# A change to a kernel

A Trainium2 kernel in raw Bass. Each change is traced through the code before it is run; then its result is given, and at the end why.

## The inputs

From the reference program:

~~~python
kernel_name = 'mk_vit_tower_cls_d2_tok_img768_r4_572872'
~~~

The reference program's inputs, by name, type and shape:

~~~text
x: float32 [32, 3, 112, 112]
cls_tok: float32 [1, 1, 192]
L0_tok_W: float32 [192, 768]
L0_attn_V_w: float32 [16, 192]
L0_attn_U_w: float32 [192, 16]
L0_attn_E1_w: float32 [64, 192]
L0_attn_E1_b: float32 [64]
L0_attn_E2_w: float32 [3, 64]
L0_attn_E2_b: float32 [3]
L0_attn_a_base: float32 [192]
L0_attn_a_delta: float32 [192]
L0_attn_C_w: float32 [192, 192]
L0_attn_G_w: float32 [192, 192]
L0_attn_G_b: float32 [192]
L0_ffn_Wg: float32 [192, 8]
L0_ffn_W1: float32 [8, 192, 768]
L0_ffn_b1: float32 [8, 768]
L0_ffn_W2: float32 [8, 768, 192]
L0_ffn_b2: float32 [8, 192]
L1_attn_Wqr: float32 [192, 192]
L1_attn_Wqi: float32 [192, 192]
L1_attn_Wkr: float32 [192, 192]
L1_attn_Wki: float32 [192, 192]
L1_attn_Wv: float32 [192, 192]
L1_ffn_enc_w: float32 [192, 64]
L1_ffn_enc_b: float32 [64]
L1_ffn_sw_w: float32 [64, 8]
L1_ffn_sw_b: float32 [8]
L1_ffn_w1: float32 [8, 192, 64]
L1_ffn_b1: float32 [8, 64]
L1_ffn_w2: float32 [8, 64, 192]
L1_ffn_b2: float32 [8, 192]
~~~

## The kernel

This version passes the check below. Parts that the changes do not touch are left out, as marked.

~~~python
from contextlib import ExitStack
import concourse.bass as bass
from concourse import mybir
ALU = mybir.AluOpType
ACT = mybir.ActivationFunctionType
AX = mybir.AxisListType
F32 = mybir.dt.float32
I32 = mybir.dt.int32
P = 128
B, T, D = 32, 50, 192
FG = 96
HALF = 64
CB = 8
CT = CB * T
CW = CB * HALF
TILES = CB // 2
CHUNKS = B // CB
NT = B // 2
PAIRS = NT // 2
RING = 4
PW = 2 * P
KC = 6
E = 8
HID = 768
HC = HID // P
RE = 64
R1 = 64
HEADS, DH = 12, 16
HG = 3
EPS = 1e-5
HW = 2 * T
# ... lines 32 to 39 left out
ROW = D + 2
Y_ROWS = NT * P
SKIP = float(1 << 20)
SBUF_START = 16512
TIE = -2.0 ** -25
OFF = 1e18
FAR = 1e38
def build(nc, A, out):
    with ExitStack() as ctx:
        here = [SBUF_START]
        def sb(name, shape, dt=F32):
            size = 4
            for n in shape[1:]:
                size *= n
            t = nc.alloc_sbuf_tensor_at(name, shape, dt, offset=here[0])
            here[0] += -(-size // 32) * 32
            return t
        def sem(name):
            return ctx.enter_context(nc.semaphore(name))
        def seqs(ap):
            return ap.rearrange("p (s t) -> p s t", t=HALF)[:, :, 0:T]
        def packed(ap):
            return ap.rearrange("p (s t) -> p s t", t=T)
        ps = ctx.enter_context(nc.psum_tensor("ps", [P, 8, 512], F32))
        w_tok = sb("w_tok", [P, KC, D])
# ... lines 65 to 71 stand in the diff
        tanh_delta = sb("tanh_delta", [FG, 2])
        half_e2_b = sb("half_e2_b", [FG, 2])
        lam_scale = sb("lam_scale", [FG, 2])
        lam_bias = sb("lam_bias", [FG, 2])
        lam_mid = sb("lam_mid", [FG, 2])
        c_w = sb("c_w", [FG, 2, D])
        g_w = sb("g_w", [FG + 1, 2, D])
        gate_w = sb("gate_w", [FG, 2, E])
        ident = sb("ident", [P, P])
        neg_half = sb("neg_half", [P, TILES])
        eps = sb("eps", [P, TILES])
        to_kk = sb("to_kk", [P, P])
        def two(name, shape, dt=F32):
            return [sb(f"{name}{u}", shape, dt) for u in range(2)]
        stats = [sb(f"stats{n}", [P, TILES, 6]) for n in range(4)]
        meanvar = [sb(f"meanvar{n}", [P, TILES, 2]) for n in range(4)]
        rstd = [sb(f"rstd{n}", [P, TILES]) for n in range(4)]
        x_tok = two("x_tok", [P, TILES, D])
        xT = two("xT", [FG + E, 2, CW])
        h = sb("h", [P, NT, D])
        ramp = sb("ramp", [P, TABLE])
        ramp_int = sb("ramp_int", [P, TABLE], I32)
        expert_rank = sb("expert_rank", [P, E])
        later = sb("later", [P, P])
# ... lines 96 to 116 left out
        rows = sb("rows", [P, 2, NT], I32)
# ... lines 118 to 120 left out
        second_part = sb("second_part", [P, 1])
        y_place = two("y_place", [P, 1])
        y_place_now = two("y_place_now", [P, 1], I32)
        is_second = two("is_second", [P, 1])
        all_gates = sb("all_gates", [P, NT, 2])
        counts = sb("counts", [P, E])
        steps128 = sb("steps128", [P, MOST_TILES])
        n_tiles = sb("n_tiles", [P, E])
        ones_e = sb("ones_e", [P, E])
        tiles_to = sb("tiles_to", [P, E])
        tile_expert = sb("tile_expert", [P, TABLE])
        tiles_behind = sb("tiles_behind", [P, TABLE])
        live = sb("live", [P, TABLE])
        tile_row = sb("tile_row", [P, TABLE])
        load_row = sb("load_row", [P, TABLE])
        tile_expert_int = sb("tile_expert_int", [P, TABLE], I32)
        load_row_int = sb("load_row_int", [P, TABLE], I32)
        next_row_int = sb("next_row_int", [P, E], I32)
        zeros = sb("zeros", [P, ROW])
        shared = here[0]
        patches = two("patches", [P, TILES, KC, P])
        def ring(name, shape):
            return [sb(f"{name}{n}", shape) for n in range(RING)]
# ... lines 144 to 150 stand in the diff
        gelu_y = ring("gelu_y", [P, 2, D])
        tanh_g = ring("tanh_g", [P, 2, D])
        x2_tok = ring("x2_tok", [P, 2, ROW])
        experts_at = here[0]
        w1_low = sb("w1_low", [P, E, HID])
        w1_high = sb("w1_high", [P, E, HID // 2])
        b1 = sb("b1", [P, E, HC])
        w2 = sb("w2", [P, E, HC * D])
        b2 = sb("b2", [P, E, D])
        here[0] = gelu_at
        over = sb("over", [P, E, MOST_TILES])
        behind = sb("behind", [P, TABLE, E - 1])
        here[0] = shared
        wq = sb("wq", [FG, 2, HG * P])
        wk = sb("wk", [FG, 2, HG * P])
        wv = sb("wv", [FG, 2, D])
        enc_w = sb("enc_w", [FG, 2, R1])
        enc_b = sb("enc_b", [R1, 1])
        sw_w = sb("sw_w", [R1 + 1, E])
        s_w1 = sb("s_w1", [FG + E, 2, E * R1])
        s_w2 = sb("s_w2", [P, 4, D])
        s_b2 = sb("s_b2", [FG + E, D])
        assert here[0] <= shared + 2 * 4 * KC * CW
# ... lines 174 to 267 left out
        kk_map_step = sem("kk_map_step")
# ... lines 269 to 326 left out
        tanh_done = sem("tanh_done")
        out_done = [sem("out_done0"), sem("out_done1")]
        FREE0, YS0, YSP0 = 2, 2, 2
        ROUTE_STEPS, ROW_STEPS = 10, 5
        ALL_SCATTERED = 16 * 4 * PAIRS // RING
        def pair_of(buffers, c):
            return buffers[c // 2 % 2][:, 2 * (c % 2):2 * (c % 2) + 2]
        def turned_pair(rows, c, g):
            return xT[c // 2 % 2][rows, g, PW * (c % 2):PW * (c % 2) + PW]
        def first_bank(c):
            return 2 + 2 * (c % 3)
        def second_bank(c):
            return 3 + 2 * (c % 3)
        def group(bank, g, width=PW):
            return ps[0:FG, bank, PW * g:PW * g + width]
        def both_groups(bank):
            return ps[0:FG, bank, :].rearrange("p (g s t) -> p g s t", g=2, t=HALF)[:, :, :, 0:T]
        def one_tile(bank, i):
            return ps[:, bank, D * i:D * i + D]
        def tile_pair(bank):
            return ps[:, bank, 0:2 * D].rearrange("p (i d) -> p i d", i=2)
        def repeat(ap, n):
            return bass.AP(ap.tensor, ap.offset, [list(ap.ap[0]), [0, n], *map(list, ap.ap[1:])])
# ... lines 350 to 356 stand in the diff
            (g_w[FG:FG + 1, 1, :], A["Gb"]), (gate_w[:, :, :], A["Wg"]),
        ]
# ... lines 359 to 365 stand in the diff
        LATE = 16 * (len(late_loads) + E)
        def tokv(slot, width=D):
            return ps[:, slot:slot + 2, 0:2 * width].rearrange("p b (i d) -> p b i d", i=2)
        def zero_tails(engine, experts):
            engine.wait_ge(next_rows_done, 1)
            for e in experts:
                row = engine.value_load(next_row_int[0:1, e:e + 1], min_val=0, max_val=NULL_ROW - P)
                engine.dma_start(xs_dram[bass.ds(row, P), :], zeros[:, :]).then_inc(
                    tails_zero if experts[0] == 0 else act_tails_zero, 16)
        with nc.Block() as block:
            @block.sync
            def _(sp):
                def load_patches(c):
                    sp.dma_start(pair_of(patches, c), A["patches"][:, 2 * c:2 * c + 2, :, :]).then_inc(patches_in[c % RING], 16)
                def load_expert(e):
                    sp.dma_start(w1_low[:, e, :], A["W1_low"][e]).then_inc(w_in, 16)
                    sp.dma_start(w1_high[:, e, :], A["W1_high"][e]).then_inc(w_in, 16)
                    sp.dma_start(w2[:, e, :], A["W2"][e]).then_inc(w_in, 16)
                    sp.dma_start(b2[:, e, :], A["b2"][e].to_broadcast([P, D])).then_inc(w_in, 16)
                def load_rows(v, row):
                    sp.dma_start(xs[v][:, 0:D], xs_dram[bass.ds(row, P), 0:D]).then_inc(xs_in, 16)
                    sp.dma_start(xs[v][:, D:D + HALF + 2], xs_dram[bass.ds(row, P), P:ROW]).then_inc(xs_in, 16)
                for part in range(2):
                    k = slice(KC // 2 * part, KC // 2 * part + KC // 2)
                    sp.dma_start(patches[0][:, 0, k, :], A["patches"][:, 0, k, :]).then_inc(first_load[part], 16)
                sp.dma_start(patches[0][:, 1, :, :], A["patches"][:, 1, :, :]).then_inc(second_in, 16)
                sp.wait_ge(cls_zero, 1)
                for row in (0, HALF):
                    sp.dma_start(cls[row:row + 1, :], A["cls"]).then_inc(cls_in, 16)
# ... lines 395 to 398 left out
                sp.dma_start(b1[:, :, :], A["b1"]).then_inc(w_in, 16)
# ... lines 400 to 405 left out
                sp.dma_start(xs_dram[NULL_ROW:NULL_ROW + P, :], zeros[:, :]).then_inc(null_zero, 16)
                sp.dma_start(ys_dram[:, :].rearrange("(s t) d -> s t d", t=HALF)[:, T:HALF, :],
                             repeat(zeros[0:2 * Y_ROWS // HALF, 0:D], HALF - T)).then_inc(null_zero, 16)
                sp.wait_ge(patch_done, PAIRS)
                for dst, src in late_loads:
                    sp.dma_start(dst, src).then_inc(late_in, 16)
# ... lines 412 to 422 left out
                for e in range(E):
                    sp.dma_start(s_w1[FG + e:FG + e + 1, 1, R1 * e:R1 * e + R1], A["s_b1"][e:e + 1, :]).then_inc(late_in, 16)
# ... lines 425 to 457 left out
                for u in range(2):
                    sp.wait_ge(out_done[u], 16 * CHUNKS)
            @block.gpsimd
            def _(pool):
                nc.gpsimd.memset(neg_half[:, :], -0.5)
                nc.gpsimd.memset(eps[:, :], EPS)
                nc.gpsimd.memset(ident[:, :], 0.0).then_inc(ident_step, 1)
                pool.wait_ge(ident_step, 1)
                nc.gpsimd.affine_select(out=ident[:, :], in_=ident[:, :], compare_op=ALU.not_equal, fill=1.0,
                                        base=0, pattern=[[-1, P]], channel_multiplier=1).then_inc(ident_step, 1)
                nc.gpsimd.iota(ramp_int[:, :], [[1, TABLE]], base=0, channel_multiplier=0).then_inc(ramp_done, 1)
                nc.gpsimd.iota(row_index_int[:, :], [[1, 1]], base=0, channel_multiplier=1).then_inc(ramp_done, 1)
                nc.gpsimd.memset(every[:, :], 1.0).then_inc(later_step, 1)
                pool.wait_ge(later_step, 1)
                nc.gpsimd.affine_select(out=later[:, :], in_=every[:, :], compare_op=ALU.is_gt, fill=0.0,
                                        base=0, pattern=[[1, P]], channel_multiplier=-1).then_inc(later_step, 1)
                halves = to_kk[:, :].rearrange("p (h two d) -> p h two d", h=4, two=2)
                nc.gpsimd.memset(to_kk[:, :], 0.0).then_inc(kk_map_step, 1)
                pool.wait_ge(kk_map_step, 1)
                nc.gpsimd.affine_select(out=halves[:, :, 0, :], in_=halves[:, :, 0, :], compare_op=ALU.not_equal,
                                        fill=-1.0, base=-DH, pattern=[[-2 * DH, 4], [-1, DH]],
                                        channel_multiplier=1).then_inc(kk_map_step, 1)
                pool.wait_ge(kk_map_step, 2)
# ... lines 481 to 486 stand in the diff
                    nc.gpsimd.tensor_tensor(root, variance, eps[:, 0:tiles], ALU.add).then_inc(added, 1)
                    pool.wait_ge(added, n)
                    nc.gpsimd.tensor_tensor(root, root, neg_half[:, 0:tiles], ALU.pow).then_inc(rooted_done, 1)
                def inverse_deviation(norm, c):
                    if norm < 2:
                        rooted(pair_of(meanvar[2 * norm:2 * norm + 2], c)[:, :, 1], pair_of(rstd[2 * norm:2 * norm + 2], c), c + 1,
                               var_done[norm], eps_added[norm], rstd_done[norm])
                    else:
                        rooted(meanvar[norm - 2][:, :, 1], rstd[norm - 2][:, :], c + 1,
                               var_done[norm], eps_added[norm], rstd_done[norm])
                def scatter(c):
                    pool.wait_ge(rows_done, c + 1)
                    for i in range(2):
                        for k in range(2):
                            nc.gpsimd.indirect_dma_start(
                                out=xs_dram[:, :],
                                out_offset=bass.IndirectOffsetOnAxis(ap=rows[:, k, 2 * c + i:2 * c + i + 1], axis=0),
                                in_=x2_tok[c % RING][:, i, :], in_offset=None, bounds_check=ROWS - 1,
                                oob_is_err=False).then_inc(scattered[c % RING], 16)
                inverse_deviation(0, 0)
                inverse_deviation(0, 1)
                for c in range(PAIRS):
                    if c + 2 < PAIRS:
# ... lines 510 to 519 left out
                for tt in range(MOE_TILES // 2):
                    for v in range(2):
                        pool.wait_ge(y_place_now_done, 2 * tt + v + 1)
                        pool.wait_ge(ys_done, YS0 + 2 * tt + v + 1)
                        nc.gpsimd.indirect_dma_start(
                            out=ys_dram[:, :], out_offset=bass.IndirectOffsetOnAxis(ap=y_place_now[v][:, 0:1], axis=0),
# ... lines 526 to 537 left out
            def _(pe):
# ... lines 539 to 558 left out
                        if c == 0 and i == 0 and k % (KC // 2) == 0:
                            pe.wait_ge(first_load[k // (KC // 2)], 32)
                        mm = pe.matmul(ps[:, c % 2, D * i:D * i + D], pair_of(patches, c)[:, i, k, :], w_tok[:, k, :],
                                       start=(k == 0), stop=(k == KC - 1))
                    if i:
                        mm.then_inc(patch_done, 1)
                def turn_embedded(c):
                    pe.wait_ge(x_done[0], c + 1)
                    if c >= 3:
                        pe.wait_ge(rows_done, c - 2)
                    for g in range(2):
                        for i in range(2):
                            mm = pe.transpose(group(first_bank(c), g)[:, P * i:P * i + P],
                                              pair_of(x_tok, c)[:, i, FG * g:FG * g + FG], ident[:, :])
                    mm.then_inc(xT_in_psum[0], 1)
                def encode(c):
                    pe.wait_ge(xT_done[0], c + 1)
                    if c >= 3:
                        pe.wait_ge(tanh_g_done, c - 2)
                    for g in range(2):
                        k = FG + g
                        mm = pe.matmul(ps[0:RE + 16, second_bank(c), 0:2 * HW], ev_w[0:k, g, :],
                                       seqs(turned_pair(slice(0, k), c, g)), start=(g == 0), stop=(g == 1))
                    mm.then_inc(ze_done, 1)
# ... lines 583 to 590 stand in the diff
                                       gelu_e[c % RING][:, :], start=True, stop=True)
                    mm.then_inc(bu_done, 1)
                def gate(c):
                    pe.wait_ge(tanh_alpha_done, c + 1)
                    for i in range(2):
                        for g in range(2):
                            mm = pe.matmul(one_tile(second_bank(c), i),
                                           turned_pair(slice(0, FG + g), c, g)[:, P * i:P * i + P], g_w[0:FG + g, g, :],
                                           start=(g == 0), stop=(g == 1))
                    mm.then_inc(gate_in_psum, 1)
                def read_state(c):
                    pe.wait_ge(scan_done, c + 1)
                    for i in range(2):
                        for g in range(2):
                            mm = pe.matmul(one_tile(first_bank(c), i), sT[c % RING][:, g, P * i:P * i + P], c_w[:, g, :],
                                           start=(g == 0), stop=(g == 1))
                    mm.then_inc(y_in_psum, 1)
                def turn_routed(c):
                    pe.wait_ge(x_done[1], c + 1)
                    for g in range(2):
                        for i in range(2):
                            mm = pe.transpose(group(first_bank(c), g)[:, P * i:P * i + P],
                                              x2_tok[c % RING][:, i, FG * g:FG * g + FG], ident[:, :])
                    mm.then_inc(xT_in_psum[1], 1)
                def gate_logits(c):
                    pe.wait_ge(xT_done[1], c + 1)
                    for i in range(2):
                        for g in range(2):
                            mm = pe.matmul(ps[:, first_bank(c), E * i:E * i + E], routedT[c % 2][:, g, P * i:P * i + P],
                                           gate_w[:, g, :], start=(g == 0), stop=(g == 1))
                    mm.then_inc(logits_in_psum, 1)
                def rank_choices(c):
                    dst = ps[:, first_bank(c), 64:64 + 3 * E]
                    pe.wait_ge(chosen_done, c + 1)
                    pe.matmul(dst, later[:, :], chosen[c][:, :, :].rearrange("p i e -> p (i e)"), start=True, stop=False)
                    for n in range(1, 3):
                        mm = pe.matmul(dst[:, E * n:], every[:, :],
                                       chosen[c][:, 0:3 - n, :].rearrange("p i e -> p (i e)"),
                                       start=False, stop=(n == 2))
                    mm.then_inc(ranks_in_psum, 1)
                for c in range(2):
                    for i in range(2):
                        embed(c, i)
                pe.wait_ge(ident_step, 2)
# ... lines 635 to 640 stand in the diff
                        read_state(c - 1)
                    encode(c)
                    if c + 2 < PAIRS:
                        embed(c + 2, 0)
                    elif c == PAIRS - 2:
                        pe.wait_ge(embedded, PAIRS)
                    if c + 2 >= PAIRS:
                        keep_awake(0, 2)
                    drive(c)
                    if c >= 2:
                        rank_choices(c - 2)
                    if c + 2 < PAIRS:
                        embed(c + 2, 1)
                    else:
                        keep_awake(0, 3)
                    if c:
                        turn_routed(c - 1)
                    gate(c)
                    if c:
                        gate_logits(c - 1)
                c = PAIRS - 1
                read_state(c)
                keep_awake(0, 1)
# ... lines 664 to 728 left out
                pe.wait_ge(kk_map_step, 3)
# ... lines 730 to 735 left out
                def queries_keys(c, groups):
                    for j in groups:
# ... lines 738 to 741 left out
                        for bank, w, there in ((2 + 2 * j, wq, q_in_psum), (3 + 2 * j, wk, k_in_psum)):
                            for g in range(2):
                                if j == 0 and w is wq:
                                    group_there(2, c + 1, g)
                                mm = pe.matmul(ps[:, bank, 0:CT], w[:, g, P * j:P * j + P], seqs(xT[0][0:FG, g, :]),
                                               start=(g == 0), stop=(g == 1))
                            mm.then_inc(there, 1)
                def values(c):
# ... lines 750 to 752 left out
                    for s_ in range(CB):
                        for odd in range(2):
                            for g in range(2):
                                mm = pe.matmul(ps[HALF * odd:HALF * odd + HALF, s_ // 4,
                                                  FG * (s_ % 4):FG * (s_ % 4) + FG],
                                               xT[0][0:FG, g, HALF * s_:HALF * s_ + HALF],
# ... lines 759 to 769 left out
                def scores(c, i):
# ... lines 771 to 777 left out
                    for j in range(HG):
                        for b in range(2):
                            for r in range(4):
                                mm = pe.matmul(ps[HALF * b:HALF * b + HALF, r, HW * j:HW * j + HW],
# ... lines 782 to 817 left out
                def encode(c):
                    for g in range(2):
                        group_there(3, c + 1, g)
                        mm = pe.matmul(ps[0:R1, FFN[c][2], 0:CT], enc_w[:, g, :], seqs(xT[1][0:FG, g, :]),
                                       start=(g == 0), stop=(g == 1))
                    mm.then_inc(enc_in_psum, 1)
                def switch_logits(c):
                    pe.wait_ge(enc_done, c + 1)
                    for i in range(TILES):
                        mm = pe.matmul(ps[:, FFN[c][3], E * i:E * i + E], xeT[:, P * i:P * i + P], sw_w[:, :],
                                       start=True, stop=True)
                    mm.then_inc(s_logits_in_psum, 1)
                def turned_choice(c):
                    pe.wait_ge(onehot_done, c + 1)
                    for i in range(TILES):
                        mm = pe.matmul(ps[FG:FG + E, FFN[c][3], P * i:P * i + P], s_onehot[:, i, :], ident[:, :],
                                       start=True, stop=True)
                    mm.then_inc(onehotT_in_psum, 1)
                def hidden(c, g, parts):
                    k = FG + E * g
                    for m in parts:
                        mm = pe.matmul(ps[:, FFN[c][m], 0:CT], s_w1[0:k, g, P * m:P * m + P],
                                       seqs(xT[1][0:k, g, :]), start=(g == 0), stop=(g == 1))
                        if g == 1:
                            mm.then_inc(s_hid_in_psum, 1)
                def outputs(c, half):
                    pe.wait_ge(s_hid_done, 4 * c + 4)
                    pe.wait_ge(out_ready, c)
                    for i in range(2 * half, 2 * half + 2):
# ... lines 847 to 853 stand in the diff
                queries_keys(0, range(HG))
                values(0)
                mapped_keys(0)
                for c in range(CHUNKS):
                    later_ffn = c > 0
                    more = c + 1 < CHUNKS
                    if later_ffn:
                        pe.wait_ge(q_done, 3 * c + 3)
                        pe.wait_ge(k_done, 3 * c + 3)
                        turn(3, 1, FFN[c - 1][0], c)
                    scores(c, 0)
                    if later_ffn:
                        encode(c - 1)
                    scores(c, 1)
                    if later_ffn:
                        switch_logits(c - 1)
                        hidden(c - 1, 0, range(3))
                    if not later_ffn:
                        keep_awake(5, 8)
                    scores(c, 2)
                    if later_ffn:
                        turned_choice(c - 1)
                    scores(c, 3)
# ... lines 877 to 912 left out
                hidden(c, 1, range(4))
                for half in range(2):
                    outputs(c, half)
            @block.scalar
            def _(act):
                for part in range(2):
                    k = slice(KC // 2 * part, KC // 2 * part + KC // 2)
                    act.dma_start(w_tok[:, k, :], A["w_tok"][:, k, :]).then_inc(first_load[part], 16)
                for dst, src in loads:
                    act.dma_start(dst, src).then_inc(load, 16)
                act.wait_ge(load, LOADED)
                nc.scalar.activation(tanh_delta[:, :], a_delta[:, :], ACT.Tanh).then_inc(tanh_done, 1)
                def turned(norm, u, banks, n):
                    for g in range(2):
                        act.wait_ge(xT_in_psum[norm], 2 * n - 1 + g)
                        nc.scalar.copy(seqs(xT[u][0:FG, g, :]), seqs(ps[0:FG, banks + g, :])).then_inc(xT_done[norm], 1)
                def embedded_turned(c):
                    act.wait_ge(xT_in_psum[0], c + 1)
                    if c >= RING:
                        act.wait_ge(gate_in_psum, c - RING + 1)
                    nc.scalar.copy(xT[c // 2 % 2][0:FG, :, PW * (c % 2):PW * (c % 2) + PW].rearrange(
                        "p g (s t) -> p g s t", t=HALF)[:, :, :, 0:T], both_groups(first_bank(c))).then_inc(xT_done[0], 1)
                def encoded(c):
# ... lines 936 to 942 stand in the diff
                def decay(c):
                    act.wait_ge(bu_done, c + 1)
                    if c >= RING:
                        act.wait_ge(scan_done, c - RING + 1)
                    for g in range(2):
                        last = nc.scalar.activation(seqs(lam[c % RING][:, g, :]), packed(group(second_bank(c), g, 2 * HW)),
                                                    ACT.Tanh, bias=half_e2_b[:, g:g + 1], scale=0.5)
                    last.then_inc(tanh_alpha_done, 1)
                    act.wait_ge(tanh_alpha_done, c + 1)
                    for g in range(2):
                        last = nc.scalar.activation(seqs(lam[c % RING][:, g, :]), seqs(lam[c % RING][:, g, :]),
                                                    ACT.Tanh, bias=lam_bias[:, g:g + 1],
                                                    scale=lam_scale[:, g:g + 1])
                    last.then_inc(tanh_lam_done, 1)
                def gated(c):
                    act.wait_ge(gate_in_psum, c + 1)
                    if c >= RING:
                        act.wait_ge(gated_done, c - RING + 1)
                    nc.scalar.activation(tanh_g[c % RING][:, :, :], tile_pair(second_bank(c)), ACT.Tanh,
                                         scale=0.5).then_inc(tanh_g_done, 1)
                def state_read(c):
                    act.wait_ge(y_in_psum, c + 1)
                    if c >= RING:
                        act.wait_ge(h_done, c - RING + 1)
                    nc.scalar.activation(gelu_y[c % RING][:, :, :], tile_pair(first_bank(c)), ACT.Gelu).then_inc(gelu_y_done, 1)
                def routed_turned(c):
# ... lines 969 to 971 left out
                    nc.scalar.copy(routedT[c % 2][:, :, :], ps[0:FG, first_bank(c), :].rearrange("p (g t) -> p g t", g=2)
# ... lines 973 to 1007 left out
                with act.Fori(0, MOE_TILES // 2) as tt:
                    for v in range(2):
# ... lines 1010 to 1012 left out
                        for m in range(3):
                            last = nc.scalar.activation(hidT[v][:, m, :], ps[:, 4 + 2 * v, P * m:P * m + P],
                                                        ACT.Relu, bias=b1_act_now[v][:, m:m + 1])
                        last.then_inc(hidT_act_done, 1)
# ... lines 1017 to 1029 left out
                def low_values(c):
# ... lines 1031 to 1033 left out
                    for bank in range(2):
                        last = nc.scalar.copy(
                            vals[0:HALF, 4 * bank:4 * bank + 4, :, 0, 0:DH],
                            ps[0:HALF, bank, 0:4 * FG].rearrange("p (s h d) -> p s h d", s=4, d=DH))
                    last.then_inc(v_low_done, 1)
# ... lines 1039 to 1044 left out
                def square(c, i):
# ... lines 1046 to 1049 left out
                    nc.scalar.activation(squares[i % 2][:, :, :, :].rearrange("p (r j) c k -> p r (j c k)", r=4),
                                         ps[:, 0:4, 0:HG * HW], ACT.Square).then_inc(squares_done, 1)
# ... lines 1052 to 1076 left out
                def turned_choice(c):
                    act.wait_ge(onehotT_in_psum, c + 1)
                    nc.scalar.copy(xT[1][FG:FG + E, 1, :], ps[FG:FG + E, FFN[c][3], :]).then_inc(onehotT_done, 1)
# ... lines 1080 to 1131 left out
            def _(dve):
                nc.vector.memset(cls[:, :], 0.0).then_inc(cls_zero, 1)
                for n in range(RING):
                    nc.vector.memset(lam[n][:, :, :].rearrange("p g (s t) -> p (g s) t", t=HALF)[:, :, T:HALF], 0.0)
                    nc.vector.memset(zT[n][RE:RE + 16, :].rearrange("p (s t) -> p s t", t=HALF)[:, :, T:HALF], 0.0)
                for u in range(2):
                    nc.vector.memset(xT[u][0:FG, :, :].rearrange("p g (s t) -> p (g s) t", t=HALF)[:, :, T:HALF], 0.0)
                    last = nc.vector.memset(xT[u][FG:FG + 1, 1, :], 1.0)
                last.then_inc(pads_done, 1)
                nc.vector.memset(zeros[:, 0:D], 0.0)
                nc.vector.memset(zeros[:, D:ROW], SKIP)
# ... lines 1143 to 1164 left out
                for c in range(PAIRS):
                    last = nc.vector.memset(chosen[c][:, :, :], 0.0)
                last.then_inc(const_done, 1)
# ... lines 1168 to 1173 left out
                def norm_stats(norm, u, src, n):
                    for i in range(TILES):
                        last = nc.vector.bn_stats(stats[u][:, i, :], src(i))
                    last.then_inc(stats_done[norm], 1)
                    dve.wait_ge(stats_done[norm], n)
                    for i in range(TILES):
                        last = nc.vector.bn_aggr(meanvar[u][:, i, :], stats[u][:, i, :])
                    last.then_inc(var_done[norm], 1)
                def norm_apply(norm, u, src, n):
                    dve.wait_ge(rstd_done[norm], n)
                    for i in range(TILES):
                        last = nc.vector.tensor_scalar(x_tok[u][:, i, :], src(i), meanvar[u][:, i, 0:1],
                                                       rstd[u][:, i:i + 1], ALU.subtract, ALU.mult)
                    last.then_inc(x_done[norm], 1)
                def pair_stats(norm, c, src):
                    bn, mv = stats[2 * norm:2 * norm + 2], meanvar[2 * norm:2 * norm + 2]
                    for i in range(2):
                        last = nc.vector.bn_stats(pair_of(bn, c)[:, i, :], src(i))
                    last.then_inc(stats_done[norm], 1)
                    dve.wait_ge(stats_done[norm], c + 1)
                    for i in range(2):
                        last = nc.vector.bn_aggr(pair_of(mv, c)[:, i, :], pair_of(bn, c)[:, i, :])
                    last.then_inc(var_done[norm], 1)
                def pair_apply(norm, c, src, dst):
                    mv, root = pair_of(meanvar[2 * norm:2 * norm + 2], c), pair_of(rstd[2 * norm:2 * norm + 2], c)
                    dve.wait_ge(rstd_done[norm], c + 1)
                    for i in range(2):
                        last = nc.vector.tensor_scalar(dst(i), src(i), mv[:, i, 0:1], root[:, i:i + 1],
                                                       ALU.subtract, ALU.mult)
                    last.then_inc(x_done[norm], 1)
                def embedding_added(c):
# ... lines 1205 to 1207 left out
                    nc.vector.tensor_tensor(h_plus_x[c % RING][:, :, :], tile_pair(c % 2), repeat(cls[:, :], 2),
# ... lines 1209 to 1223 left out
                def scan(c):
                    dve.wait_ge(tanh_lam_done, c + 1)
                    for g in range(2):
                        last = nc.vector.tensor_scalar(seqs(lam[c % RING][:, g, :]), seqs(lam[c % RING][:, g, :]),
                                                       0.5, 0.5, ALU.mult, ALU.add)
                    last.then_inc(lam_done, 1)
# ... lines 1230 to 1233 left out
                    nc.vector.tensor_tensor_scan(sT[c % RING][:, :, :].rearrange("p g t -> p (g t)"),
                                                 lam[c % RING][:, :, :].rearrange("p g t -> p (g t)"),
                                                 ps[0:FG, first_bank(c), :], 0.0, ALU.mult, ALU.add).then_inc(scan_done, 1)
# ... lines 1237 to 1256 left out
                def route(c):
                    n = c + 1
                    k = ROUTE_STEPS * c
                    got = ps[:, first_bank(c), 0:2 * E].rearrange("p (i e) -> p i e", e=E)
# ... lines 1261 to 1263 left out
                    one, two_ = all_first[:, bass.ds(2 * c, 2), :], all_second[:, bass.ds(2 * c, 2), :]
# ... lines 1265 to 1269 left out
                    nc.vector.scalar_tensor_tensor(ranked, shifted, TIE, repeat(expert_rank[:, :], 2),
# ... lines 1271 to 1274 left out
                    nc.vector.tensor_tensor(one, ranked, spread(code, E), ALU.is_equal).then_inc(route_step, 1)
                    dve.wait_ge(route_step, k + 5)
                    nc.vector.scalar_tensor_tensor(rest, one, -FAR, shifted, ALU.mult, ALU.add).then_inc(route_step, 1)
# ... lines 1278 to 1282 left out
                    nc.vector.scalar_tensor_tensor(ranked, rest, TIE, repeat(expert_rank[:, :], 2),
# ... lines 1284 to 1289 left out
                    nc.vector.tensor_tensor(chosen[c][:, 0:2, :], one, two_, ALU.add).then_inc(chosen_done, 1)
                def rows_of(c):
# ... lines 1292 to 1294 left out
                    got = ps[:, first_bank(c), 64:64 + 2 * E].rearrange("p (i e) -> p i e", e=E)
                    dve.wait_ge(ranks_in_psum, n)
                    nc.vector.tensor_tensor(at, got, repeat(next_row[:, :], 2), ALU.add).then_inc(row_step, 1)
                    dve.wait_ge(row_step, k + 1)
                    nc.vector.tensor_tensor(next_row[:, :], ps[:, first_bank(c), 64 + 2 * E:64 + 3 * E],
# ... lines 1300 to 1306 left out
                    nc.vector.tensor_scalar(rows[:, :, bass.ds(2 * c, 2)], row_sum[c % 2][:, :, :], valid[:, 0:1],
# ... lines 1308 to 1352 left out
                linked(nc.vector.tensor_tensor(over[:, :, :], spread(counts[:, :], MOST_TILES), repeat(steps128[:, :], E), ALU.is_gt))
                linked(nc.vector.tensor_reduce(n_tiles[:, :], over[:, :, :], AX.X, ALU.add))
                linked(nc.vector.tensor_tensor_scan(tiles_to[:, :], ones_e[:, :], n_tiles[:, :], 0.0, ALU.mult, ALU.add))
                linked(nc.vector.tensor_tensor(behind[:, :, :], spread(ramp[:, :], E - 1), repeat(tiles_to[:, 0:E - 1], N),
                                               ALU.is_ge))
                linked(nc.vector.tensor_reduce(tile_expert[:, :], behind[:, :, :], AX.X, ALU.add))
                linked(nc.vector.tensor_tensor(behind[:, :, :], behind[:, :, :], repeat(n_tiles[:, 0:E - 1], N), ALU.mult))
# ... lines 1360 to 1376 left out
                nc.vector.memset(s_w1[FG:FG + E, 1, :], -OFF).then_inc(off_done, 1)
# ... lines 1378 to 1398 left out
                with dve.Fori(0, MOE_TILES // 2) as tt:
                    for v in range(2):
# ... lines 1401 to 1403 left out
                        for m in range(3):
                            last = nc.vector.tensor_scalar(hidT[v][:, 3 + m, :], ps[:, 5 + 2 * v, P * m:P * m + P],
                                                           b1_dve_now[v][:, m:m + 1], 0.0, ALU.add, ALU.max)
                        last.then_inc(hidT_dve_done, 1)
# ... lines 1408 to 1441 left out
                def add_experts(c):
                    for out_of, gate, added in ((y_first, 0, first_added), (y_second, 1, moe_added)):
                        dve.wait_ge(gathered[gate][c % 2], 16 * (c // 2 + 1))
                        for i in range(TILES):
                            n = c * TILES + i
                            last = nc.vector.scalar_tensor_tensor(
                                h_tile(c, i), out_of[c % 2][:, i, :], all_gates[:, n, gate:gate + 1],
                                h_tile(c, i), ALU.mult, ALU.add)
                        last.then_inc(added, 1)
# ... lines 1451 to 1462 left out
                def high_values(c):
# ... lines 1464 to 1466 left out
                    for bank in range(2):
                        last = nc.vector.tensor_copy(
                            vals[HALF:P, 4 * bank:4 * bank + 4, :, 1, 0:DH],
                            ps[HALF:P, bank, 0:4 * FG].rearrange("p (s h d) -> p s h d", s=4, d=DH))
                    last.then_inc(v_high_done, 1)
# ... lines 1472 to 1476 left out
                def add_squares(c, i):
                    n = TILES * c + i
                    dst = sc[:, HEADS * i:HEADS * i + HEADS, 0:T]
# ... lines 1480 to 1482 left out
                    nc.vector.tensor_tensor(dst, squares[i % 2][:, :, 0, :], squares[i % 2][:, :, 1, :],
                                            ALU.add).then_inc(sc2_done, 1)
                    dve.wait_ge(sc2_done, n + 1)
                    nc.vector.tensor_reduce(sc[:, HEADS * i:HEADS * i + HEADS, T], dst, AX.X,
# ... lines 1487 to 1498 left out
                def context(c, i):
# ... lines 1500 to 1513 left out
                    last = nc.vector.bn_stats(stats[1][:, i, :], h_tile(c, i))
                    if i == TILES - 1:
                        last.then_inc(stats_done[3], 1)
                def attended_norm(c):
                    dve.wait_ge(stats_done[3], c + 1)
                    for i in range(TILES):
                        last = nc.vector.bn_aggr(meanvar[1][:, i, :], stats[1][:, i, :])
                    last.then_inc(var_done[3], 1)
# ... lines 1522 to 1524 left out
                def route(c):
# ... lines 1526 to 1535 left out
                    nc.vector.scalar_tensor_tensor(s_rank[:, :, :], s_logits[:, :, :], TIE,
                                                   repeat(expert_rank[:, :], TILES),
# ... lines 1538 to 1545 left out
                def output(c, half):
# ... lines 1547 to 1555 left out
                    for i in range(2 * half, 2 * half + 2):
                        last = nc.vector.scalar_tensor_tensor(
                            out_tok[c % 2][:, i, :], tokv(4)[:, i // 2, i % 2, :], s_prob[:, i:i + 1],
                            h_tile(c, i), ALU.mult, ALU.add)
                    if half:
                        last.then_inc(out_ready, 1)
# ... lines 1562 to 1588 left out
                            output(c - 1, 1)
                    if c + 2 < CHUNKS:
                        normed(c + 2)
                    turned_weights(c, 0)
                    for i in range(TILES):
                        if i + 1 < TILES:
                            turned_weights(c, i + 1)
                        context(c, i)
                    attended_norm(c)
                    if more:
                        keys(c + 1, range(EARLY[c].stop, HG))
                        high_values(c + 1)
                        mapped_keys(c + 1)
                    else:
                        output(c - 1, 1)
                route(CHUNKS - 1)
                for half in range(2):
                    output(CHUNKS - 1, half)
def _layout(x, cls_tok, L0_tok_W, L0_attn_V_w, L0_attn_U_w, L0_attn_E1_w, L0_attn_E1_b, L0_attn_E2_w, L0_attn_E2_b,
            L0_attn_a_base, L0_attn_a_delta, L0_attn_C_w, L0_attn_G_w, L0_attn_G_b, L0_ffn_Wg, L0_ffn_W1, L0_ffn_b1,
            L0_ffn_W2, L0_ffn_b2, L1_attn_Wqr, L1_attn_Wqi, L1_attn_Wkr, L1_attn_Wki, L1_attn_Wv, L1_ffn_enc_w,
            L1_ffn_enc_b, L1_ffn_sw_w, L1_ffn_sw_b, L1_ffn_w1, L1_ffn_b1, L1_ffn_w2, L1_ffn_b2):
    import numpy as np
# ... lines 1612 to 1617 stand in the diff
    np_["patches"] = np.ascontiguousarray(full.reshape(KC, P, NT, P).transpose(1, 2, 0, 3))
    np_["w_tok"] = np.ascontiguousarray(np.asarray(L0_tok_W).T.reshape(KC, P, D).transpose(1, 0, 2))
    np_["cls"] = np.asarray(cls_tok).reshape(1, D)
# ... lines 1621 to 1628 stand in the diff
    np_["C"] = groups(np.asarray(L0_attn_C_w).T)
    np_["G"] = groups(np.asarray(L0_attn_G_w).T)
    np_["Gb"] = np.asarray(L0_attn_G_b).reshape(1, D)
    np_["Wg"] = groups(L0_ffn_Wg)
    w1 = np.asarray(L0_ffn_W1)
    np_["W1_low"] = np.ascontiguousarray(w1[:, 0:P, :])
    np_["W1_high"] = np.concatenate([w1[:, P:D, 0:HID // 2], w1[:, P:D, HID // 2:HID]], 1)
    np_["b1"] = np.ascontiguousarray(np.asarray(L0_ffn_b1).reshape(E, HC, P).transpose(2, 0, 1))
    np_["W2"] = np.asarray(L0_ffn_W2).reshape(E, HC, P, D).transpose(0, 2, 1, 3).reshape(E, P, HC * D)
    np_["b2"] = np.asarray(L0_ffn_b2).reshape(E, 1, D)
    def complex_heads(re, im):
        both = np.stack([np.asarray(re).reshape(HEADS, DH, D), np.asarray(im).reshape(HEADS, DH, D)], 1)
        return groups(both.reshape(HEADS * 2 * DH, D).T)
    np_["Wq"] = complex_heads(L1_attn_Wqr, L1_attn_Wqi)
    np_["Wk"] = complex_heads(L1_attn_Wkr, L1_attn_Wki)
    order = [(n % HG) * 4 + n // HG for n in range(HEADS)]
    wv = np.asarray(L1_attn_Wv).reshape(HEADS, DH, D)[order[0::2] + order[1::2]]
    np_["Wv"] = groups(wv.reshape(D, D).T)
    np_["enc_w"] = groups(L1_ffn_enc_w)
    np_["enc_b"] = np.asarray(L1_ffn_enc_b).reshape(R1, 1)
    np_["sw"] = np.concatenate([np.asarray(L1_ffn_sw_w), np.asarray(L1_ffn_sw_b)[None]], 0)
# ... lines 1650 to 1656 stand in the diff
    import concourse.bacc as _bacc
    from concourse import mybir as _mybir
    from concourse.bass_utils import run_bass_kernel_spmd as _run
    nc = _bacc.Bacc("TRN2", target_bir_lowering=False, num_devices=1)
    laid = _layout(**inputs)
    arrays, A = {}, {}
    for name, a in laid.items():
        arrays[f"in_{name}"] = _np.ascontiguousarray(a)
        A[name] = nc.dram_tensor(f"in_{name}", a.shape, _mybir.dt.from_np(a.dtype), kind="ExternalInput").ap()
    out = nc.dram_tensor("out_0", (B * T, D), _mybir.dt.from_np(_np.dtype("float32")), kind="ExternalOutput").ap()
    build(nc, A, out)
    r = _run(nc, [arrays], core_ids=[0])
    return r.results[0]["out_0"].reshape(B, T, D)
~~~

## The check

Each version is built for the chip and then run in the instruction-level simulator with its race detector on. The run must end, and the outputs must be finite and agree with the reference within bounds. A version can fail by a data race, a semaphore race, a deadlock, NaN or inf, wrong values, a read of memory that it has not written, or a refusal by the build. The simulator fills memory that was never written with NaN and refuses most reads of bytes that still belong to an earlier tile.

## Change 1, to the kernel above

~~~diff
--- before.py
+++ after.py
@@ -65,7 +65,7 @@
         cls = sb("cls", [P, D])
         u_w = sb("u_w", [RE + 16, D])
         ev_w = sb("ev_w", [FG + 1, 2, RE + 16])
-        e2_w = sb("e2_w", [64, D])
+        e2_w = sb("e2_w", [FG, D])
         e2_b = sb("e2_b", [FG, 2])
         a_base = sb("a_base", [FG, 2])
         a_delta = sb("a_delta", [FG, 2])
@@ -144,7 +144,7 @@
         h_plus_x = ring("h_plus_x", [P, 2, D])
         routedT = two("routedT", [FG, 2, PW])
         zT = ring("zT", [RE + 16, PW])
-        gelu_e = ring("gelu_e", [64, 2 * HW])
+        gelu_e = ring("gelu_e", [FG, 2 * HW])
         lam = ring("lam", [FG, 2, PW])
         sT = ring("sT", [FG, 2, PW])
         gelu_at = here[0]
@@ -350,7 +350,7 @@
         def spread(ap, n):
             return bass.AP(ap.tensor, ap.offset, [*map(list, ap.ap), [0, n]])
         loads = [
-            (ev_w[0:FG, :, :], A["EV"]), (ev_w[FG:FG + 1, 1, :], A["E1b"]), (u_w[RE:RE + 16, :], A["U"]),
+            (ev_w[0:FG, :, :], A["EV"]), (ev_w[FG:FG + 1, 1, :], A["E1b"]), (u_w[:, :], A["U"]),
             (e2_w[:, :], A["E2"]), (e2_b[:, :], A["E2b"]),
             (a_base[:, :], A["a_base"]), (a_delta[:, :], A["a_delta"]),
             (c_w[:, :, :], A["C"]), (g_w[0:FG, :, :], A["G"]),
@@ -359,7 +359,7 @@
         late_loads = [
             (wq[:, :, :], A["Wq"]), (wk[:, :, :], A["Wk"]), (wv[:, :, :], A["Wv"]),
             (enc_w[:, :, :], A["enc_w"]), (enc_b[:, :], A["enc_b"]), (sw_w[:, :], A["sw"]),
-            (s_w1[0:FG, :, :], A["s_w1"]), (s_w2[:, :, :], A["s_w2"]), (s_b2[FG:FG + E, :], A["s_b2"]),
+            (s_w1[0:FG, :, :], A["s_w1"]), (s_w2[:, :, :], A["s_w2"]), (s_b2[:, :], A["s_b2"]),
         ]
         LOADED = 16 * len(loads)
         WEIGHTS = 4 * 16 * E + 16
@@ -481,6 +481,15 @@
                 nc.gpsimd.affine_select(out=halves[:, :, 1, :], in_=halves[:, :, 1, :], compare_op=ALU.not_equal,
                                         fill=1.0, base=0, pattern=[[-2 * DH, 4], [-1, DH]],
                                         channel_multiplier=1).then_inc(kk_map_step, 1)
+                pool.wait_ge(kk_map_step, 3)
+                for one in zT:
+                    last = nc.gpsimd.memset(one[0:RE, :], 0.0)
+                last.then_inc(kk_map_step, 1)
+                pool.wait_ge(kk_map_step, 4)
+                for one in gelu_e:
+                    last = nc.gpsimd.memset(one[RE:FG, :], 0.0)
+                last.then_inc(kk_map_step, 1)
+                pool.wait_ge(kk_map_step, 5)
                 def rooted(variance, root, n, done, added, rooted_done):
                     tiles = root.shape[1]
                     pool.wait_ge(done, n)
@@ -583,8 +592,8 @@
                 def drive(c):
                     pe.wait_ge(zT_done, c + 1)
                     for g in range(2):
-                        pe.matmul(group(first_bank(c), g), u_w[RE:RE + 16, FG * g:FG * g + FG],
-                                  zT[c % RING][RE:RE + 16, :], start=True, stop=True)
+                        pe.matmul(group(first_bank(c), g), u_w[:, FG * g:FG * g + FG],
+                                  zT[c % RING][:, :], start=True, stop=True)
                     pe.wait_ge(gelu_e_done, c + 1)
                     for g in range(2):
                         mm = pe.matmul(group(second_bank(c), g, 2 * HW), e2_w[:, FG * g:FG * g + FG],
@@ -635,6 +644,7 @@
                 pe.wait_ge(pads_done, 1)
                 pe.wait_ge(load, LOADED)
                 pe.wait_ge(rank_maps_done, 1)
+                pe.wait_ge(kk_map_step, 5)
                 for c in range(PAIRS):
                     turn_embedded(c)
                     if c:
@@ -847,7 +857,7 @@
                         dst = tokv(4)[:, i // 2, i % 2, :]
                         for m in range(4):
                             pe.matmul(dst, s_hidT[:, m, P * i:P * i + P], s_w2[:, m, :], start=(m == 0), stop=False)
-                        mm = pe.matmul(dst, xT[1][FG:FG + E, 1, P * i:P * i + P], s_b2[FG:FG + E, :],
+                        mm = pe.matmul(dst, xT[1][0:FG + E, 1, P * i:P * i + P], s_b2[:, :],
                                        start=False, stop=True)
                     mm.then_inc(s_out_in_psum, 1)
                 turn(2, 0, 0, 1)
@@ -936,7 +946,7 @@
                     act.wait_ge(ze_done, c + 1)
                     if c >= RING:
                         act.wait_ge(bu_done, c - RING + 1)
-                    nc.scalar.activation(gelu_e[c % RING][:, :], ps[0:RE, second_bank(c), 0:2 * HW],
+                    nc.scalar.activation(gelu_e[c % RING][0:RE, :], ps[0:RE, second_bank(c), 0:2 * HW],
                                          ACT.Gelu).then_inc(gelu_e_done, 1)
                     nc.scalar.copy(seqs(zT[c % RING][RE:RE + 16, :]),
                                    packed(ps[RE:RE + 16, second_bank(c), 0:2 * HW])).then_inc(zT_done, 1)
@@ -1612,6 +1622,9 @@
     np_ = {}
     def groups(w):
         return np.ascontiguousarray(np.reshape(np.asarray(w), (2, FG, -1)).transpose(1, 0, 2))
+    def framed(w, above, rows):
+        return np.concatenate([np.zeros((above, w.shape[1]), w.dtype), w,
+                               np.zeros((rows - above - w.shape[0], w.shape[1]), w.dtype)])
     p = np.asarray(x).reshape(B, 3, 7, 16, 7, 16).transpose(3, 5, 1, 0, 2, 4).reshape(HID, B, T - 1)
     full = np.zeros((HID, B, HALF), p.dtype)
     full[:, :, 1:T] = p
@@ -1621,8 +1634,8 @@
     v = np.asarray(L0_attn_V_w).T
     np_["EV"] = groups(np.concatenate([np.asarray(L0_attn_E1_w).T, v], 1))
     np_["E1b"] = np.concatenate([np.asarray(L0_attn_E1_b), np.zeros(16, v.dtype)]).reshape(1, RE + 16)
-    np_["U"] = np.ascontiguousarray(np.asarray(L0_attn_U_w).T)
-    np_["E2"] = np.ascontiguousarray(np.repeat(np.asarray(L0_attn_E2_w), D // 3, axis=0).T)
+    np_["U"] = framed(np.asarray(L0_attn_U_w).T, RE, RE + 16)
+    np_["E2"] = framed(np.repeat(np.asarray(L0_attn_E2_w), D // 3, axis=0).T, 0, FG)
     np_["E2b"] = np.ascontiguousarray(np.repeat(np.asarray(L0_attn_E2_b), D // 3).reshape(2, FG).T)
     np_["a_base"] = np.ascontiguousarray(np.asarray(L0_attn_a_base).reshape(2, FG).T)
     np_["a_delta"] = np.ascontiguousarray(np.asarray(L0_attn_a_delta).reshape(2, FG).T)
@@ -1650,7 +1663,7 @@
     np_["s_w1"] = groups(np.asarray(L1_ffn_w1).transpose(1, 0, 2).reshape(D, E * R1))
     np_["s_b1"] = np.asarray(L1_ffn_b1)
     np_["s_w2"] = np.asarray(L1_ffn_w2).reshape(4, P, D).transpose(1, 0, 2)
-    np_["s_b2"] = np.asarray(L1_ffn_b2)
+    np_["s_b2"] = framed(np.asarray(L1_ffn_b2), FG, FG + E)
     return np_
 def kernel(**inputs):
     import numpy as _np
~~~

### Trace

1. The hunks in order.
- `e2_w` goes from 64 to `FG` = 96 partitions.
- `gelu_e` ring (4 buffers) goes from 64 to 96 partitions.
- The `U` load fills `u_w[:, :]`, 80 rows instead of rows 64 to 79.
- The `s_b2` load fills rows 0 to 103 instead of 96 to 103.
- Pool gains eight memsets on `zT[0:64]` and `gelu_e[64:96]`; `kk_map_step` now runs to 5.
- `drive` contracts over 80 rows of `u_w` and `zT`.
- PE gains `pe.wait_ge(kk_map_step, 5)`.
- `outputs` contracts over rows 0 to 103 of `xT[1]` and `s_b2`.
- The Gelu activation writes `gelu_e[0:RE]`.
- `_layout` gains `framed`, used for `U`, `E2` and `s_b2`.

2. Allocation. `sb` multiplies `shape[1:]` only. `e2_w` stays 192*4 = 768 bytes per partition and `gelu_e` stays 2*100*4 = 800 bytes. No offset moves, so no later buffer or overlay shifts. Closed by `for n in shape[1:]`.

3. Host shapes. `U`: the transpose is (16, 192); `framed(w, 64, 80)` puts 64 zero rows above and 80-64-16 = 0 below, giving (80, 192) for `u_w` [80, 192]. `E2`: repeating by D // 3 = 64 gives 192 columns after the transpose, over 64 rows; `framed(w, 0, 96)` adds 32 rows below, giving (96, 192). `s_b2`: (8, 192), with `framed(w, 96, 104)`, gives (104, 192). Real rows lie at 64 to 79, 0 to 63 and 96 to 103, the partitions the old operands used. The number of loads is unchanged, so `LOADED` and `LATE` still count correctly.

4. Semaphore `kk_map_step`. Pool: the `to_kk` memset makes 1, the first `affine_select` makes 2, the second makes 3. The new `pool.wait_ge(kk_map_step, 3)` passes; four `zT` memsets follow, the last making 4; wait 4; four `gelu_e` memsets, the last making 5; wait 5. Can a wait be met by a different increment? Each increment follows a wait for the preceding value, on one engine, so every value has a single source. The later `pe.wait_ge(kk_map_step, 3)` finds 5 already and still implies that `to_kk` is finished.

5. Do the first three memsets of each four finish before the increment? Only the fourth carries it. The Trainium skill (GPSIMD Engine Reference) says each Q7 core serves its own 16 partitions, starts its share of the next instruction after finishing its share of the present one, and that an instruction completes when all eight cores are done. All four memsets use the same partitions, so the same cores (0 to 3 for rows 0 to 63, 4 and 5 for rows 64 to 95). The fourth completing therefore covers the earlier ones. Pool writes SBUF only, so no PSUM rule is touched.

6. Deadlock? PE now waits for 5 before its `PAIRS` loop. The added Pool code waits only on Pool's own increments and stands before `inverse_deviation(0, 0)`, the first Pool work depending on other engines. Earlier Pool waits are on `ident_step`, `later_step` and `kk_map_step`, all self-incremented. No cycle.

7. Who writes each new `zT` row? Rows 0 to 63: the Pool memset, all 256 columns. Rows 64 to 79: DVE memsets the tails 50 to 63 of each 64, and the scalar copy writes the other 50 columns through `seqs(zT[c % RING][RE:RE + 16, :])`. The Pool and DVE memsets touch disjoint partitions, so their lack of order is harmless. With c = 0, 1, 2, 3 the four buffers are used first; c = 4 returns to buffer 0, and c = 15 uses buffer 3. Rows 0 to 63 are never rewritten in the printed pair code and remain zero. `drive(0)` follows the wait for 5, `pads_done` and `load`.

8. `gelu_e`. Rows 0 to 63 come from the activation, now explicitly `[0:RE, :]`; leaving that output at 96 partitions against 64 input partitions would have been a mismatch, but it is cut. Rows 64 to 95 are Pool zeros over all 200 columns. The operands of the drive matmul are `e2_w[:, ...]`, K = 96, and `gelu_e[c % RING][:, :]`, K = 96. Matching. Reuse at c >= 4 waits `bu_done >= c - 3`, incremented by the last matmul that reads the buffer; c = 15 waits for 12, the read for c = 11, in the same slot 3.

9. Matmul legality. `u_w[:, 96g:96g+96]` and `zT[:, :]` both start at partition 0 with 80 rows; the output is 96 partitions, 256 columns, inside one bank. The `e2` pair has 96 rows and 200 columns. Zero weights times zero data add nothing. PSUM groups and flags are unchanged.

10. Late `s_b2` load. Offsets from `shared`: wq 3072, wk 3072, wv 1536, enc_w 512, enc_b 32, sw_w 32, s_w1 4096, s_w2 3072, s_b2 768 make 16192 bytes, inside the two `patches` buffers (24576). The load now writes rows 0 to 95 of that strip as well. These rows also held patches, but `sp.wait_ge(patch_done, PAIRS)` precedes the loop over `late_loads`, and the patches are read only by the embed matmuls ahead of that count.

11. Values in `outputs`. The new lhsT is `xT[1][0:104, 1, 128i:128i+128]`. Rows 0 to 95: token columns are written by the scalar `turned` copy, tails by the initial DVE memset to 0, and the part-one copies also skip the tails through `[:, :, :, 0:T]`. Rows 96 to 103 come from the full-width `turned_choice` copy. All are written and finite, and the new `s_b2` rows are zero, so the sum equals the old one. The preceding `hidden(c, 1, ...)` already reads `s_w1[0:104]` against the same 104 rows, but only token columns; the tail columns here rest on the memset.

12. Is there a new write-after-read on `xT[1][0:96, 1]`? Before, the last reader was `hidden` g = 1; now it is `outputs(c, 1)`. The next writer is scalar `turned(3, 1, ...)`, gated by `xT_in_psum[norm]` from PE. If `outputs(c - 1)` precedes the next `turn(3, ...)` on PE, matmuls complete in program order by the Trainium skill (TensorE: Matmul & The Clock Gate), so the increment covers the read.

13. Steady case for step 12: PE iteration c + 1 waits `k_done` for `3 * (c + 1) + 3` before turning FFN chunk c. In DVE iteration c a printed `output(c - 1, 1)` stands before `keys(c + 1, ...)`; that output consumes the PE result. This agrees with order, although the body of `keys` is left out.

14. The last transition, chunk 6 to 7, lies in left-out PE lines 877 to 912. The printed end has `hidden(c, 1, range(4))` then `outputs(c, half)` for chunk 7. The printed lines show no sign of `turn(3)` for chunk 7 ahead of `outputs(6, 1)`, but do not exclude it. No failure can be claimed there.

15. Weighing. Every padded row has a writer ordered before its first read, zero weights sit against finite data, and the semaphore counts agree. The riskiest new access is the read of `xT[1][0:FG]` in `outputs`, against the next `turned(3)` copy; the gate `act.wait_ge(xT_in_psum[norm], 2 * n - 1 + g)` orders it when PE order is as in step 13, with the left-out tail as the remaining doubt. The forecast is a pass; a data race there would be the first alternative.

Verdict before the run: it passes the check (chance of passing: 85 in 100).

### Result

The version passed the check. It also gave the right result on a Trainium2 chip.

## Why change 1 passed

A near version failed with a data race:

~~~text
RaceCondition: Serialization hazard (Pool instruction with Q7 core 0 writing SBUF partitions 64-79 then Pool instruction with Q7 core 4 writing SBUF partitions 64-79): the earlier instruction is Pool instruction #24 and engine Pool is only synchronized with Pool instructions through #20 when the current instruction issues; two Q7 cores both reading, or both writing, the same 16 SBUF partitions at the same time can corrupt data and hang the Pool engine (seen on trn2 hardware). Make the Pool engine wait for the earlier instruction's completion before it issues the current one.
Earlier instruction:
[cut]
~~~

From that version to this one:

~~~diff
--- before.py
+++ after.py
@@ -482,9 +482,13 @@
                                         fill=1.0, base=0, pattern=[[-2 * DH, 4], [-1, DH]],
                                         channel_multiplier=1).then_inc(kk_map_step, 1)
-                for below, n in ((zT, 3), (gelu_e, 4)):
-                    pool.wait_ge(kk_map_step, n)
-                    for one in below:
-                        last = nc.gpsimd.memset(one[0:RE, :] if below is zT else one[RE:FG, :], 0.0)
-                    last.then_inc(kk_map_step, 1)
+                pool.wait_ge(kk_map_step, 3)
+                for one in zT:
+                    last = nc.gpsimd.memset(one[0:RE, :], 0.0)
+                last.then_inc(kk_map_step, 1)
+                pool.wait_ge(kk_map_step, 4)
+                for one in gelu_e:
+                    last = nc.gpsimd.memset(one[RE:FG, :], 0.0)
+                last.then_inc(kk_map_step, 1)
+                pool.wait_ge(kk_map_step, 5)
                 def rooted(variance, root, n, done, added, rooted_done):
                     tiles = root.shape[1]
~~~

The easiest place to break is the Pool's own queue after the `gelu_e[RE:FG]` memsets. Those start at partition 64, so, by the settled rule that Pool cores are counted from the operand's start partition, core 0 writes 64 to 79. The next Pool compute work printed is `rooted`, called from `inverse_deviation(0, 0)`. Its operands are `[P, ...]` buffers starting at partition 0, so core 4 writes 64 to 79. The bytes differ, but two cores share sixteen partitions.

`pool.wait_ge(kk_map_step, 5)`, the closing line of the new block, makes the Pool wait for the last memset before `rooted`. The near version looped over `((zT, 3), (gelu_e, 4))`, waiting before each group and never after the second. Its message shows core 0 then core 4 on 64-79, synchronized only through #20 when #24 is the earlier instruction. The pair is likely a `gelu_e` memset and the first `rooted` add. `rooted`'s wait on `var_done` comes from DVE and does not cover the memsets.

The opposite change of start, from the `to_kk` work to the `gelu_e` memsets, is covered by `pool.wait_ge(kk_map_step, 3)`. The arithmetic is unchanged because the added weight rows are zero and the added data finite.

The trace in hindsight. The forecast was right, but the place that could break was not examined: step 4 only counted the wait for 5, and step 15 called the `xT[1][0:FG]` read the riskiest. Step 5, "4 and 5 for rows 64 to 95", is false: those memsets start at 64, so they run on cores 0 and 1. Step 7, "c = 15 uses buffer 3", is false: `PAIRS` is 8, so the last trip is c = 7, also slot 3. Step 8, "c = 15 waits for 12", is false: c = 7 waits for 4, the read for c = 3. Step 14, "chunk 6 to 7", is false: `CHUNKS` is 4, so it is 2 to 3. Steps 13 and 14 rested on left-out lines; the pass settles that `xT` doubt for the simulator.

To carry over. When added Pool instructions start at another partition than their neighbours on the Pool queue, map cores from each operand's start, and check for a Pool wait on completion at both ends of the added block, even where the bytes differ.
